# Cross-attention with layer norm, then an int8-quantised gated feed-forward layer

A Trainium2 kernel in raw Bass, and a series of changes to it. Each change is traced through the code, then its result is given.

`prepare` projects keys and values, quantises the feed-forward weights to int8 codes, and transposes them as bf16 on the tensor engine through the three slots of `tp`. `attend` pipelines 16 blocks of 512 tokens over four group slots each: unrolled slots run before and after a `Fori` loop, so one slot handles normalisation, scoring, softmax and output projection of different blocks. `expand` and `contract` then walk the blocks with two buffer halves indexed by `p`, coding activations to int8, casting to bf16 and multiplying. Every engine runs its own stream, and counting semaphores order the hand-overs between them within a phase. `Chain` orders dependent vector instructions by waiting for each stepped instruction's own increment, with a base advanced by `per_turn` inside loops.

## The inputs

The reference program's inputs, by name, type and shape:

~~~text
x: float32 [4, 2048, 512]
ctx_1024: float32 [4, 77, 512]
L0_xattn_Wq: float32 [512, 512]
L0_xattn_Wo: float32 [512, 512]
L0_ffn_clip_x: float32 [1]
L0_ffn_clip_down: float32 [1]
L0_ffn_w_gate: float32 [1408, 512]
L0_ffn_w_up: float32 [1408, 512]
L0_ffn_w_down: float32 [512, 1408]
~~~

## The kernel

This version passes the check below. Parts that the changes do not touch are left out, as marked.

~~~python
from contextlib import ExitStack
import numpy as np
import concourse.bass as bass
from concourse import mybir
P = 128
F32 = mybir.dt.float32
F32R = mybir.dt.float32r
BF16 = mybir.dt.bfloat16
I8 = mybir.dt.int8
ACT = mybir.ActivationFunctionType
ALU = mybir.AluOpType
AX = mybir.AxisListType
RMAX = bass.bass_isa.ReduceOp.max
BATCH, SEQ, D = 4, 2048, 512
KEYS = 77
HEADS = 16
DH = D // HEADS
INNER = 1408
EPS = 1e-5
QMAX = 127.0
KT = D // P
HG = P // DH
GROUPS = D // P
TOK = 512
TT = TOK // P
BLOCKS = BATCH * SEQ // TOK
BPB = SEQ // TOK
TILES = BLOCKS * TT
IT = INNER // P
SM_SCALE = float(DH) ** -0.5
STEPS = 4 * BLOCKS
assert GROUPS == 4 and TT == 4 and BPB % 2 == 0 and BLOCKS % 2 == 0
def after(eng, sem, n, cap=STEPS):
    if isinstance(n, int):
        if n <= 0:
            return
        n = min(n, cap)
    eng.wait_ge(sem, n)
class Chain:
    def __init__(self, eng, sem):
        self.eng, self.sem, self.n, self.base = eng, sem, 0, 0
    def step(self, ins):
        ins.then_inc(self.sem, 1)
        self.n += 1
        self.eng.wait_ge(self.sem, self.base + self.n)
    def enter_loop(self, u, per_turn):
        self.before, self.per = self.base + self.n, per_turn
        self.base, self.n = u * per_turn + self.before, 0
# ... lines 49 to 51 left out
def xattn_ffn(nc, x, ctxT, WqT, WoT, clip_x, clip_down, w_gate, w_up, w_down, ident, negsel, out):
    dram = lambda n, s, dt: nc.dram_tensor(n, s, dt, kind="Internal").ap()
# ... lines 54 to 62 left out
    with ExitStack() as top:
        keep = lambda n, s, dt=F32: top.enter_context(nc.sbuf_tensor(n, s, dt))
# ... lines 65 to 74 left out
        with ExitStack() as ffn:
            keep2 = lambda n, s, dt=F32: ffn.enter_context(nc.sbuf_tensor(n, s, dt))
# ... lines 77 to 88 left out
def prepare(nc, ctxT, WqT, clip_x, clip_down, w_gate, w_up, w_down, ident,
            kbd_d, kt_d, v_d, gu_d, dn_d, id32, id16, wscale, dscale, clips, sig):
    NK = BATCH * KEYS
    with ExitStack() as st:
        sb = lambda n, s, dt=F32: st.enter_context(nc.sbuf_tensor(n, s, dt))
        ps = lambda n, s, dt=F32: st.enter_context(nc.psum_tensor(n, s, dt))
        sem = lambda n: st.enter_context(nc.semaphore(n))
# ... lines 96 to 109 left out
        codeb = sb("p_codeb", [P, 2 * IT, D], BF16)
        codedb = sb("p_codedb", [P, KT, INNER], BF16)
        gut = sb("p_gut", [P, KT, 2 * INNER], BF16)
        dnt = sb("p_dnt", [P, IT, D], BF16)
        esig = sb("p_esig", [P, 2])
        kp = ps("p_kp", [P, 2, 512])
        tp = ps("p_tp", [P, 3, 1024], BF16)
        sp_ = ps("p_sp", [P, 512])
        in_id, in_kv, in_g, in_u, in_d, in_c = (sem("p_in_" + n) for n in ("id", "kv", "g", "u", "d", "c"))
        s_k, s_kev, s_z, s_amax, s_inv, s_code, s_codeb, s_t, s_tev, s_esig, s_diag, s_ds, s_out, s_id, s_own, s_codedb = (
            sem("p_" + n) for n in ("k", "kev", "z", "amax", "inv", "code", "codeb", "t", "tev", "esig", "diag",
                                    "ds", "out", "idc", "own", "codedb"))
        NT = IT + (IT + 1) // 2
        with nc.Block() as block:
            @block.sync
            def _(sp):
                sp.dma_start(wq[:], WqT.rearrange("(k p) d -> p k d", p=P)).then_inc(in_kv, 16)
                sp.dma_start(cx[:], ctxT.rearrange("(k p) n -> p k n", p=P)).then_inc(in_kv, 16)
                sp.dma_start(id32[:], ident).then_inc(in_id, 16)
                sp.dma_start(raw[:, 0:IT], w_gate.rearrange("(t p) d -> p t d", p=P)).then_inc(in_g, 16)
                sp.dma_start(raw[:, IT:], w_up.rearrange("(t p) d -> p t d", p=P)).then_inc(in_u, 16)
                sp.dma_start(rawd[:], w_down.rearrange("(t p) d -> p t d", p=P)).then_inc(in_d, 16)
                sp.dma_start(clips[:, 0:1], clip_x.rearrange("(a b) -> a b", a=1).to_broadcast([P, 1])).then_inc(in_c, 16)
                sp.dma_start(clips[:, 1:2], clip_down.rearrange("(a b) -> a b", a=1).to_broadcast([P, 1])).then_inc(in_c, 16)
                sp.wait_ge(s_kev, GROUPS * 2 + BATCH)
                for b in range(BATCH):
                    sp.dma_start(kbd_d[b], kbd[:, b].rearrange("p g h k -> p (g h k)").bitcast(F32)).then_inc(s_out, 16)
                    sp.dma_start(kt_d[b], kt[:, b].rearrange("p s g k -> p (s g k)").bitcast(F32)).then_inc(s_out, 16)
                    sp.dma_start(v_d[b], v[:, b]).then_inc(s_out, 16)
                sp.wait_ge(s_tev, IT)
                sp.dma_start(gu_d, gut[:].rearrange("p k n -> p (k n)")).then_inc(s_out, 16)
                sp.wait_ge(s_tev, NT)
                sp.dma_start(dn_d, dnt[:].rearrange("p k n -> p (k n)")).then_inc(s_out, 16)
                sp.wait_ge(s_out, 16 * (3 * BATCH + 2))
            @block.gpsimd
            def _(pool):
                nc.gpsimd.memset(ones[:], 1.0).then_inc(s_z, 1)
                for t in range(0, 2 * IT, 2):
                    pool.wait_ge(s_code, t + 2)
                    nc.gpsimd.tensor_copy(codeb[:, t:t + 2], code[:, t:t + 2]).then_inc(s_codeb, 1)
            @block.scalar
            def _(act):
                act.wait_ge(in_c, 32)
                nc.scalar.activation(esig[:], clips[:], ACT.Exp, scale=-1.0).then_inc(s_esig, 1)
                for b in range(BATCH):
                    act.wait_ge(s_k, GROUPS + b + 1)
                    nc.scalar.activation(v[:, b], kp[0:KEYS, (GROUPS + b) % 2], ACT.Copy).then_inc(s_kev, 1)
                act.wait_ge(s_inv, 1)
                for t in range(2 * IT):
                    if t == IT:
                        act.wait_ge(s_inv, 2)
                    nc.scalar.activation(code[:, t], raw[:, t], ACT.Copy, scale=inv[:, t:t + 1]).then_inc(s_code, 1)
                act.wait_ge(s_inv, 3)
                for t in range(KT):
                    nc.scalar.activation(coded[:, t], rawd[:, t], ACT.Copy,
                                         scale=inv[:, 2 * IT + t:2 * IT + t + 1]).then_inc(s_code, 1)
            @block.vector
            def _(dve):
                own = Chain(dve, s_own)
                own.step(nc.vector.memset(kbd[:].rearrange("p b g h k -> p (b g h k)").bitcast(F32), 0.0))
                dve.wait_ge(in_id, 16)
                nc.vector.tensor_copy(id16[:], id32[:]).then_inc(s_id, 1)
                for g in range(GROUPS):
                    dve.wait_ge(s_k, g + 1)
                    src = kp[:, g % 2, 0:NK].rearrange("p (b k) -> p b k", b=BATCH)
                    own.step(nc.vector.tensor_copy(kt[:, :, 0, g], src))
                    for j in range(HG):
                        r = slice(DH * j, DH * j + DH)
                        nc.vector.tensor_copy(kbd[r, :, g, j], kp[r, g % 2, 0:NK].rearrange("p (b k) -> p b k", b=BATCH))
                    nc.vector.tensor_tensor(kt[:, :, 1, g], src, kt[:, :, 0, g].bitcast(F32), ALU.subtract).then_inc(s_kev, 2)
                for n, (lo, hi, src, s_in) in enumerate(((0, IT, raw[:, 0:IT], in_g), (IT, 2 * IT, raw[:, IT:], in_u),
                                                         (2 * IT, 2 * IT + KT, rawd[:], in_d))):
# ... lines 182 to 184 left out
                    own.step(nc.vector.tensor_scalar(sc, amax[:, lo:hi], 1.0 / QMAX, None, ALU.mult))
                    nc.vector.reciprocal(inv[:, lo:hi], sc).then_inc(s_inv, 1)
                for t in range(KT):
                    nc.vector.tensor_scalar(diag[:, t], id32[:], dsc[:, t:t + 1], None, ALU.mult).then_inc(s_diag, 1)
                dve.wait_ge(s_esig, 1)
                own.step(nc.vector.tensor_scalar(esig[:], esig[:], 1.0, None, ALU.add))
                own.step(nc.vector.reciprocal(sig[:], esig[:]))
                for n in range(NT):
                    dve.wait_ge(s_t, n + 1)
                    if n < IT:
                        nc.vector.tensor_copy(gut[:, :, 2 * P * n:2 * P * (n + 1)],
                                              tp[:, n % 3].rearrange("p (k c) -> p k c", k=KT)).then_inc(s_tev, 1)
                    else:
                        a = 2 * (n - IT)
                        w = min(2, IT - a)
                        nc.vector.tensor_copy(dnt[:, a:a + w], tp[:, n % 3, 0:w * D].rearrange("p (k c) -> p k c", c=D)).then_inc(s_tev, 1)
                    if n == 5:
                        dve.wait_ge(s_code, 2 * IT + KT)
                        nc.vector.tensor_copy(codedb[:], coded[:]).then_inc(s_codedb, 1)
                dve.wait_ge(s_ds, 1)
                own.step(nc.vector.tensor_copy(dscale[:], sp_[:]))
            @block.tensor
            def _(pe):
                pe.wait_ge(in_kv, 32)
                for g in range(GROUPS):
                    if g >= 2:
                        pe.wait_ge(s_kev, 2 * (g - 1))
                    for k in range(KT):
                        mm = nc.tensor.matmul(kp[:, g % 2, 0:NK], wq[:, k, P * g:P * (g + 1)], cx[:, k, :],
                                              start=(k == 0), stop=(k == KT - 1))
                    mm.then_inc(s_k, 1)
                for b in range(BATCH):
                    pe.wait_ge(s_kev, 2 * GROUPS if b >= 1 else 2 * (GROUPS - 1))
                    if b >= 2:
                        pe.wait_ge(s_kev, 2 * GROUPS + b - 1)
                    for k in range(KT):
                        mm = nc.tensor.matmul(kp[0:KEYS, b % 2], cx[:, k, KEYS * b:KEYS * (b + 1)], wq[:, k, :],
                                              start=(k == 0), stop=(k == KT - 1))
                    mm.then_inc(s_k, 1)
                pe.wait_ge(s_z, 1)
                pe.wait_ge(s_id, 1)
                for n in range(IT):
                    if n >= 3:
                        pe.wait_ge(s_tev, n - 2)
                    pe.wait_ge(s_codeb, n + 1)
                    for k in range(KT):
                        for c in range(2):
                            mm = nc.tensor.transpose(tp[:, n % 3, 256 * k + P * c:256 * k + P * (c + 1)],
                                                     codeb[:, 2 * n + c, P * k:P * (k + 1)], id16[:])
                    mm.then_inc(s_t, 1)
                pe.wait_ge(s_codedb, 1)
                for n in range(IT, NT):
                    pe.wait_ge(s_tev, n - 2)
                    a = 2 * (n - IT)
                    for c in range(min(2, IT - a)):
                        for k in range(KT):
                            mm = nc.tensor.transpose(tp[:, n % 3, D * c + P * k:D * c + P * (k + 1)],
                                                     codedb[:, k, P * (a + c):P * (a + c + 1)], id16[:])
                    mm.then_inc(s_t, 1)
                pe.wait_ge(s_diag, KT)
                for t in range(KT):
                    mm = nc.tensor.matmul(sp_[:, P * t:P * (t + 1)], ones[:], diag[:, t], start=True, stop=True)
                mm.then_inc(s_ds, 1)
def attend(nc, x_t, WqT, WoT, negsel, kbd_d, kt_d, v_d, x1_d, id32, id16, mom):
    with ExitStack() as st:
        sb = lambda n, s, dt=F32: st.enter_context(nc.sbuf_tensor(n, s, dt))
        ps = lambda n, s, dt=F32: st.enter_context(nc.psum_tensor(n, s, dt))
        sem = lambda n: st.enter_context(nc.semaphore(n))
# ... lines 253 to 267 left out
        mtok = sb("a_mtok", [P, TT, HG, DH], BF16)
        mT = sb("a_mT", [P, TOK], BF16)
        neg32 = sb("a_neg32", [P, GROUPS, KEYS])
        neg = sb("a_neg", [P, GROUPS, KEYS], BF16)
        ones = sb("a_ones", [KEYS, DH])
        bst = sb("a_bst", [P, 6])
        bst1 = sb("a_bst1", [P, 6])
        mv = sb("a_mv", [P, TT, 2])
        mv1 = sb("a_mv1", [P, TT, 4])
        hold = sb("a_hold", [P, 1])
        ve = sb("a_ve", [P, TT])
        me = sb("a_me", [P, TT])
        lnv = sb("a_lnv", [P, TT])
        r0 = sb("a_r0", [P, TT])
        rt = sb("a_rt", [P, TT])
        rs = sb("a_rs", [P, TT])
        nb = sb("a_nb", [P, TT])
        S = ps("a_S", [P, 4, 512])
        Q = ps("a_Q", [P, 512])
        O = ps("a_O", [P, 512])
        A = ps("a_A", [P, 512])
        DN = ps("a_DN", [P, 512])
        OT = O[:].bitcast(BF16)
        xa_in = [[sem(f"a_xa_in{p}{g}") for g in range(TT)] for p in range(2)]
        xr_in = [[sem(f"a_xr_in{p}{g}") for g in range(TT)] for p in range(2)]
        x1_out = [[sem(f"a_x1_out{p}{g}") for g in range(TT)] for p in range(2)]
        kv_in = [sem(f"a_kv_in{p}") for p in range(2)]
        (kbd_in, w_in, c_in, w_split, consts, stat, ve_rdy, r0_rdy, rs_rdy, normed, transposed, xnT_h, xnT_l,
         q_done, qT_h, qT_l, scored, m_scored, maxed, m_split, m_turned, mT_rdy, exped, valued, ln_done,
         rcp_rdy, att_rdy, aT_h, aT_l, projected, x1_rdy, mom_own, own_d, own_a) = (sem("a_" + n) for n in (
             "kbd_in", "w_in", "c_in", "w_split", "consts", "stat", "ve_rdy", "r0_rdy", "rs_rdy", "normed",
             "transposed", "xnT_h", "xnT_l", "q_done", "qT_h", "qT_l", "scored", "m_scored", "maxed", "m_split",
             "m_turned", "mT_rdy", "exped", "valued", "ln_done", "rcp_rdy", "att_rdy", "aT_h", "aT_l",
             "projected", "x1_rdy", "mom_own", "own_d", "own_a"))
        LOOP_FROM = 1
        TURNS = (BLOCKS - 4) // 2
        def valid(c, looped, lag):
            return looped or 0 <= c + lag < BLOCKS
        def run(engine, setup, slot, chain=None, per_turn=0, final=None):
            setup()
            for c in range(-3, LOOP_FROM):
                for g in range(4):
                    slot(0, c, g, False)
            with engine.Fori(0, TURNS) as u:
                if chain:
                    chain.enter_loop(u, per_turn)
                for c in range(LOOP_FROM, LOOP_FROM + 2):
                    for g in range(4):
                        slot(u, c, g, True)
            if chain:
                chain.leave_loop(TURNS)
            for c in range(LOOP_FROM + 2 * TURNS, BLOCKS + 2):
                for g in range(4):
                    slot(0, c, g, False)
            if final:
                final()
        with nc.Block() as block:
            @block.sync
            def _(sp):
                def setup():
                    for g in range(TT):
                        sp.dma_start(xa[:, 0, g], x_t[0, g]).then_inc(xa_in[0][g], 16)
# ... lines 330 to 335 left out
                    sp.dma_start(xr[:, 1], WoT.rearrange("(k p) d -> p k d", p=P)).then_inc(w_in, 16)
                def slot(u, c, g, looped):
                    i = 2 * u + c
                    j = c % 2
# ... lines 340 to 354 left out
                    if valid(c, looped, -1):
                        jj = (c - 1) % 2
                        sp.wait_ge(x1_rdy, 4 * (i - 1) + g + 1)
                        sp.dma_start(x1_d[i - 1, g], xr[:, jj, g]).then_inc(x1_out[jj][g], 16)
                    if g == 3 and valid(c, looped, 2) and c + 2 >= 1:
# ... lines 360 to 362 left out
                def final():
                    for p in range(2):
                        for g in range(TT):
                            sp.wait_ge(x1_out[p][g], 16 * BLOCKS // 2)
                run(sp, setup, slot, final=final)
            @block.gpsimd
            def _(pool):
                nc.gpsimd.memset(ones[:], 1.0).then_inc(consts, 1)
                nc.gpsimd.memset(mtok[:], 0.0).then_inc(consts, 1)
                pool.wait_ge(c_in, 16)
                nc.gpsimd.tensor_copy(neg[:], neg32[:]).then_inc(consts, 1)
            @block.scalar
            def _(act):
                def setup():
                    for n, w in enumerate((wq, wo)):
                        act.wait_ge(w_in, 16 * (n + 1))
                        nc.scalar.activation(w[:, 0], xr[:, n], ACT.Copy).then_inc(w_split, 1)
                def slot(u, c, g, looped):
                    i = 2 * u + c
                    if g == 0 and valid(c, looped, 2):
                        after(act, ve_rdy, i + 3, BLOCKS)
                        nc.scalar.activation(lnv[:], ve[:], ACT.Ln).then_inc(own_a, 1)
                        act.wait_ge(own_a, i + 3)
                        nc.scalar.activation(r0[:], lnv[:], ACT.Exp, scale=-0.5).then_inc(r0_rdy, 1)
                    if valid(c, looped, 1):
                        after(act, q_done, 4 * (i + 1) + g + 1)
                        nc.scalar.activation(qT[:, (c + 1) % 2, 0, g], Q[:], ACT.Copy).then_inc(qT_h, 1)
                    pc, pg = (c, g - 1) if g else (c - 1, 3)
                    pn = 4 * (2 * u + pc) + pg + 1
                    if valid(pc, looped, 0):
# ... lines 393 to 395 left out
                        after(act, att_rdy, pn - 1)
                        nc.scalar.activation(rcp[:], lnd[:], ACT.Exp, scale=-1.0).then_inc(rcp_rdy, 1)
                    if valid(c, looped, 2):
                        if g == 0:
# ... lines 400 to 405 left out
                    if valid(c, looped, 2):
                        act.wait_ge(transposed, 4 * (i + 2) + g + 1)
                        nc.scalar.activation(xnT[:, c % 2, 0, :, P * g:P * (g + 1)],
                                             Q[:].rearrange("p (k t) -> p k t", k=KT), ACT.Copy).then_inc(xnT_h, 1)
                    if valid(pc, looped, 0):
                        act.wait_ge(att_rdy, pn)
                        nc.scalar.activation(aT[:, pc % 2, 0, pg], att[:], ACT.Copy).then_inc(aT_h, 1)
                run(act, setup, slot)
            @block.vector
            def _(dve):
                own = Chain(dve, own_d)
                def setup():
                    for n, w in enumerate((wq, wo)):
                        dve.wait_ge(w_split, 2 * n + 1)
                        nc.vector.tensor_tensor(w[:, 1], xr[:, n], w[:, 0].bitcast(F32), ALU.subtract).then_inc(w_split, 1)
                def slot(u, c, g, looped):
                    i = 2 * u + c
                    pc, pg = (c, g - 1) if g else (c - 1, 3)
                    pi = 2 * u + pc
                    if valid(pc, looped, 1):
                        after(dve, m_scored, 4 * (pi + 1) + pg + 1)
                        ins = nc.vector.tensor_reduce(mx[:, pg], S[:, :, 0:HG * KEYS].rearrange("p t (h k) -> p t h k", h=HG),
                                                      AX.X, ALU.max)
                        ins.then_inc(maxed, 1)
                        if pg == 3:
                            if not looped:
                                dve.wait_ge(consts, 3)
                            after(dve, maxed, 4 * (pi + 2))
                            src = mx[:].rearrange("p g t h -> p t h g")
                            mt = mtok[:].rearrange("p t h (g k) -> p t h g k", k=2)
                            for t in range(TT):
                                own.step(nc.vector.tensor_copy(mt[:, t, :, 0:GROUPS, 0], src[:, t]))
                                ins = nc.vector.tensor_tensor(mt[:, t, :, 0:GROUPS, 1], src[:, t], mt[:, t, :, 0:GROUPS, 0], ALU.subtract)
                            ins.then_inc(m_split, 1)
                    if valid(c, looped, 1):
                        after(dve, qT_h, 4 * (i + 1) + g + 1)
                        j = (c + 1) % 2
                        nc.vector.tensor_tensor(qT[:, j, 1, g], Q[:], qT[:, j, 0, g].bitcast(F32), ALU.subtract).then_inc(qT_l, 1)
                    if g == 0 and valid(c, looped, 0):
                        dve.wait_ge(m_turned, i + 1)
                        nc.vector.tensor_copy(mT[:], OT[:, 0:TOK]).then_inc(mT_rdy, 1)
                    if valid(pc, looped, 0):
                        pn = 4 * pi + pg + 1
                        dve.wait_ge(rcp_rdy, pn)
                        nc.vector.tensor_tensor(att[:], A[:], rcp[:], ALU.mult).then_inc(att_rdy, 1)
                    if g == 0 and valid(c, looped, 2):
                        dve.wait_ge(r0_rdy, i + 3)
                        own.step(nc.vector.tensor_tensor(rt[:], r0[:], r0[:], ALU.mult))
                        own.step(nc.vector.tensor_tensor(rt[:], rt[:], ve[:], ALU.mult))
                        own.step(nc.vector.tensor_scalar(rt[:], rt[:], -0.5, 1.5, ALU.mult, ALU.add))
                        own.step(nc.vector.tensor_tensor(rs[:], rt[:], r0[:], ALU.mult))
                        nc.vector.scalar_tensor_tensor(out=nb[:], in0=me[:], scalar=-1.0, in1=rs[:],
                                                       op0=ALU.mult, op1=ALU.mult).then_inc(rs_rdy, 1)
                    if valid(c, looped, 3):
                        j = (c + 3) % 2
                        dve.wait_ge(xa_in[j][g], 16 * (u + (c + 3) // 2 + 1))
                        own.step(nc.vector.bn_stats(bst[:], xa[:, j, g]))
                    if valid(pc, looped, 0):
                        dve.wait_ge(aT_h, pn)
                        j = pc % 2
                        nc.vector.tensor_tensor(aT[:, j, 1, pg], att[:], aT[:, j, 0, pg].bitcast(F32), ALU.subtract).then_inc(aT_l, 1)
                    if valid(c, looped, 3):
                        own.step(nc.vector.bn_aggr(mv[:, g], bst[:]))
                        if g == 3:
                            nc.vector.tensor_copy(me[:], mv[:, :, 0])
                            nc.vector.tensor_scalar(ve[:], mv[:, :, 1], EPS, None, ALU.add).then_inc(ve_rdy, 1)
                    if valid(c, looped, 2):
                        dve.wait_ge(xnT_h, 4 * (i + 2) + g + 1)
                        j = c % 2
                        dst = slice(P * g, P * (g + 1))
                        nc.vector.tensor_tensor(xnT[:, j, 1, :, dst], Q[:].rearrange("p (k t) -> p k t", k=KT),
                                                xnT[:, j, 0, :, dst].bitcast(F32), ALU.subtract).then_inc(xnT_l, 1)
                    if valid(c, looped, -1):
                        j = (c - 1) % 2
                        dve.wait_ge(projected, 4 * (i - 1) + g + 1)
                        dve.wait_ge(xr_in[j][g], 16 * (u + (c - 1) // 2 + 1))
                        t = xr[:, j, g]
                        nc.vector.memset(hold[:], 0.0)
                        own.step(nc.vector.tensor_tensor_reduce(t, O[:], t, 1.0, -3.0e38, ALU.add, ALU.max, mv1[:, g, 2:3]))
                        own.step(nc.vector.bn_stats(bst1[:], t))
                        nc.vector.tensor_reduce(mv1[:, g, 3:4], t, AX.X, ALU.min)
                        own.step(nc.vector.bn_aggr(mv1[:, g, 0:2], bst1[:]))
                        ins = nc.vector.tensor_copy(mom[:, i - 1, g], mv1[:, g])
                        ins.then_inc(x1_rdy, 1)
                run(dve, setup, slot, chain=own, per_turn=2 * (4 * (2 + 3) + 4 + TT))
            @block.tensor
            def _(pe):
                def setup():
                    pe.wait_ge(consts, 3)
                def slot(u, c, g, looped):
                    i = 2 * u + c
                    if valid(c, looped, 1):
                        j = (c + 1) % 2
                        if not looped:
# ... lines 500 to 542 left out
                    if valid(c, looped, -1):
# ... lines 544 to 551 left out
                        for ap, wp in ((0, 0), (0, 1), (1, 0)):
                            for k in range(KT):
                                mm = nc.tensor.matmul(O[:], aT[:, j, ap, k, P * g:P * (g + 1)], wo[:, wp, k],
                                                      start=(n == 0), stop=(n == 3 * KT - 1))
                                n += 1
                        mm.then_inc(projected, 1)
                    if valid(c, looped, 1):
                        after(pe, exped, 4 * i + g + 1)
# ... lines 560 to 579 left out
def scale_x(nc, gu_d, dn_d, gu, dn, mom, sig, wscale, xmul, xadd, gus):
    with ExitStack() as st:
        sb = lambda n, s: st.enter_context(nc.sbuf_tensor(n, s, F32))
        sem = lambda n: st.enter_context(nc.semaphore(n))
# ... lines 584 to 588 left out
        with nc.Block() as block:
            @block.sync
            def _(sp):
                sp.dma_start(gu[:].rearrange("p k n -> p (k n)"), gu_d).then_inc(w_in, 16)
                sp.dma_start(dn[:].rearrange("p k n -> p (k n)"), dn_d).then_inc(w_in, 16)
                sp.wait_ge(w_in, 32)
            @block.scalar
            def _(act):
                act.wait_ge(s_ve, 1)
                nc.scalar.activation(lnv[:], ve[:], ACT.Ln).then_inc(s_aown, 1)
                act.wait_ge(s_aown, 1)
                nc.scalar.activation(r0[:], lnv[:], ACT.Exp, scale=-0.5).then_inc(s_r0, 1)
            @block.gpsimd
            def _(pool):
                pool.wait_ge(s_tmax, 1)
                nc.gpsimd.partition_all_reduce(gmax[:], tmax[:], P, RMAX).then_inc(s_gmax, 1)
            @block.vector
            def _(dve):
                own = Chain(dve, s_own)
                nc.vector.tensor_scalar(ve[:], var, EPS, None, ALU.add).then_inc(s_ve, 1)
                own.step(nc.vector.tensor_tensor(hi[:], top, mean, ALU.subtract))
                own.step(nc.vector.tensor_tensor(lo[:], mean, low, ALU.subtract))
                own.step(nc.vector.tensor_tensor(hi[:], hi[:], lo[:], ALU.max))
                dve.wait_ge(s_r0, 1)
                own.step(nc.vector.tensor_tensor(rt[:], r0[:], r0[:], ALU.mult))
                own.step(nc.vector.tensor_tensor(rt[:], rt[:], ve[:], ALU.mult))
                own.step(nc.vector.tensor_scalar(rt[:], rt[:], -0.5, 1.5, ALU.mult, ALU.add))
                own.step(nc.vector.tensor_tensor(rs[:], rt[:], r0[:], ALU.mult))
                own.step(nc.vector.tensor_tensor(hi[:], hi[:], rs[:], ALU.mult))
                nc.vector.tensor_reduce(tmax[:], hi[:], AX.X, ALU.max).then_inc(s_tmax, 1)
                dve.wait_ge(s_gmax, 1)
                own.step(nc.vector.tensor_scalar(sx[:], gmax[:], sig[:, 0:1], 1.0 / QMAX, ALU.mult, ALU.mult))
                own.step(nc.vector.reciprocal(inv[:], sx[:]))
                own.step(nc.vector.tensor_scalar(xmul[:], rs[:], inv[:, 0:1], None, ALU.mult))
                own.step(nc.vector.scalar_tensor_tensor(out=xadd[:], in0=mean, scalar=-1.0, in1=xmul[:], op0=ALU.mult, op1=ALU.mult))
                own.step(nc.vector.tensor_scalar(gus[:], wscale[:], sx[:, 0:1], None, ALU.mult))
def expand(nc, x1_d, h_d, gu, xmul, xadd, gus, hmax, id16):
    GU = 3
    with ExitStack() as st:
        sb = lambda n, s, dt=F32: st.enter_context(nc.sbuf_tensor(n, s, dt))
        ps = lambda n, s, dt=F32: st.enter_context(nc.psum_tensor(n, s, dt))
        sem = lambda n: st.enter_context(nc.semaphore(n))
# ... lines 631 to 637 left out
        G = ps("e_G", [P, GU, TOK])
        U = ps("e_U", [P, GU, TOK])
        T = ps("e_T", [P, 2, 2 * TOK], BF16)
# ... lines 641 to 644 left out
        TURNS = BLOCKS // 2
        CHUNKS = ((0, 4), (4, 8), (8, IT))
        def bank_before(t):
            return GU if t >= GU else (IT - max(s for s in range(IT) if s % GU == t % GU)) + t
        with nc.Block() as block:
            @block.sync
            def _(sp):
                for p in range(2):
                    sp.dma_start(x1[:, p], x1_d[p].rearrange("t p d -> p t d")).then_inc(x1_in[p], 16)
                def blk(u, p, more):
                    b = 2 * u + p
                    for lo, hi in CHUNKS:
                        sp.wait_ge(h_rdy, b * IT + hi)
                        sp.dma_start(h_d[b, :, TOK * lo:TOK * hi], h[:, p, lo:hi].rearrange("p t n -> p (t n)")).then_inc(h_out[p], 16)
                    if more:
                        sp.wait_ge(coded, (b + 1) * TT)
                        sp.dma_start(x1[:, p], x1_d[b + 2].rearrange("t p d -> p t d")).then_inc(x1_in[p], 16)
                with sp.Fori(0, TURNS - 1) as u:
                    for p in range(2):
                        blk(u, p, True)
                for p in range(2):
                    blk(TURNS - 1, p, False)
                for p in range(2):
                    sp.wait_ge(h_out[p], 16 * len(CHUNKS) * TURNS)
            @block.scalar
            def _(act):
                def code(u, p, t):
                    b = 2 * u + p
                    if t == 0:
                        act.wait_ge(x1_in[p], 16 * (u + 1))
                        after(act, turned, b - 1, BLOCKS)
                    nc.scalar.activation(c8[:, p, t], x1[:, p, t], ACT.Identity, bias=xadd[:, bass.ds(b * TT + t, 1)],
                                         scale=xmul[:, bass.ds(b * TT + t, 1)]).then_inc(coded, 1)
                    if t == TT - 1:
                        act.wait_ge(coded, (b + 1) * TT)
                        nc.scalar.activation(cb[:, p], c8[:, p], ACT.Copy).then_inc(cast, 1)
                def blk(u, p, more):
                    b = 2 * u + p
                    for t in range(IT):
                        act.wait_ge(gated, b * IT + t + 1)
                        s = (p * IT + t) % 2
                        after(act, h_rdy, b * IT + t - 1, 1 << 30)
                        nc.scalar.activation(sg[:, s], G[:, t % GU], ACT.Silu, scale=gus[:, t:t + 1]).then_inc(silued, 1)
                        if more and 1 <= t <= TT:
                            code(u + p, 1 - p, t - 1)
                for t in range(TT):
                    code(0, 0, t)
                blk(0, 0, True)
                blk(0, 1, True)
                with act.Fori(1, TURNS - 1) as u:
                    for p in range(2):
                        blk(u, p, True)
                blk(TURNS - 1, 0, True)
                blk(TURNS - 1, 1, False)
            @block.vector
            def _(dve):
                def take(u, p):
                    b = 2 * u + p
                    dve.wait_ge(turned, b + 1)
                    for k in range(2):
                        ins = nc.vector.tensor_copy(cT[:, p, 2 * k:2 * k + 2], T[:, k].rearrange("p (a n) -> p a n", a=2))
                    ins.then_inc(cT_rdy, 1)
                def blk(u, p, more):
                    b = 2 * u + p
                    for t in range(IT):
                        dve.wait_ge(silued, b * IT + t + 1)
                        dve.wait_ge(upped, b * IT + t + 1)
                        if t in (0, 4, 8):
                            after(dve, h_out[p], 16 * len(CHUNKS) * u, 1 << 30)
                        s = (p * IT + t) % 2
                        nc.vector.scalar_tensor_tensor(out=h[:, p, t], in0=U[:, t % GU], scalar=gus[:, IT + t:IT + t + 1],
                                                       in1=sg[:, s], op0=ALU.mult, op1=ALU.mult).then_inc(h_rdy, 1)
                        if t > 0:
                            dve.wait_ge(h_rdy, b * IT + t)
                            nc.vector.tensor_reduce(hm[:, p, t - 1:t], h[:, p, t - 1], AX.X, ALU.max, apply_absolute_value=True)
                        if more and t == 8:
                            take(u + p, 1 - p)
                    dve.wait_ge(h_rdy, b * IT + IT)
                    nc.vector.tensor_reduce(hm[:, p, IT - 1:IT], h[:, p, IT - 1], AX.X, ALU.max,
                                            apply_absolute_value=True).then_inc(h_maxed, 1)
                    dve.wait_ge(h_maxed, b + 1)
                    dve.wait_ge(s_acc, b + 1)
                    nc.vector.tensor_tensor(hmax[:], hmax[:], hm[:, p], ALU.max).then_inc(s_acc, 1)
# ... lines 728 to 737 left out
            def _(pe):
                def turn(u, p):
                    b = 2 * u + p
                    pe.wait_ge(cast, b + 1)
                    after(pe, cT_rdy, b, BLOCKS)
                    for k in range(KT):
                        for t in range(TT):
                            mm = nc.tensor.transpose(T[:, k // 2, TOK * (k % 2) + P * t:TOK * (k % 2) + P * (t + 1)],
                                                     cb[:, p, t, P * k:P * (k + 1)], id16[:])
                    mm.then_inc(turned, 1)
                def blk(u, p, more):
                    b = 2 * u + p
                    pe.wait_ge(cT_rdy, b + 1)
                    for t in range(IT):
                        n = b * IT + t - bank_before(t) + 1
                        after(pe, silued, n, 1 << 30)
                        for k in range(KT):
                            mm = nc.tensor.matmul(G[:, t % GU], gu[:, k, P * t:P * (t + 1)], cT[:, p, k], start=(k == 0), stop=(k == KT - 1))
                        mm.then_inc(gated, 1)
                        after(pe, h_rdy, n, 1 << 30)
                        for k in range(KT):
                            mm = nc.tensor.matmul(U[:, t % GU], gu[:, k, INNER + P * t:INNER + P * (t + 1)], cT[:, p, k],
                                                  start=(k == 0), stop=(k == KT - 1))
                        mm.then_inc(upped, 1)
                        if more and t == 7:
                            turn(u + p, 1 - p)
                turn(0, 0)
                blk(0, 0, True)
                blk(0, 1, True)
                with pe.Fori(1, TURNS - 1) as u:
                    for p in range(2):
                        blk(u, p, True)
                blk(TURNS - 1, 0, True)
                blk(TURNS - 1, 1, False)
def scale_h(nc, hmax, sig, dscale, hinv, dns):
    with ExitStack() as st:
        sb = lambda n, s: st.enter_context(nc.sbuf_tensor(n, s, F32))
        sem = lambda n: st.enter_context(nc.semaphore(n))
# ... lines 776 to 779 left out
            def _(pool):
                pool.wait_ge(s_tmax, 1)
                nc.gpsimd.partition_all_reduce(gmax[:], tmax[:], P, RMAX).then_inc(s_gmax, 1)
            @block.vector
            def _(dve):
                own = Chain(dve, s_own)
                nc.vector.tensor_reduce(tmax[:], hmax[:], AX.X, ALU.max).then_inc(s_tmax, 1)
                dve.wait_ge(s_gmax, 1)
                own.step(nc.vector.tensor_scalar(sh[:], gmax[:], sig[:, 1:2], 1.0 / QMAX, ALU.mult, ALU.mult))
                own.step(nc.vector.reciprocal(hinv[:], sh[:]))
                own.step(nc.vector.tensor_scalar(dns[:], dscale[:], sh[:, 0:1], None, ALU.mult))
def contract(nc, h_d, x1_d, out_t, dn, hinv, dns):
    with ExitStack() as st:
        sb = lambda n, s, dt=F32: st.enter_context(nc.sbuf_tensor(n, s, dt))
        ps = lambda n, s, dt=F32: st.enter_context(nc.psum_tensor(n, s, dt))
        sem = lambda n: st.enter_context(nc.semaphore(n))
# ... lines 796 to 800 left out
        Y = ps("c_Y", [P, 2 * TT, D])
# ... lines 802 to 805 left out
        TURNS = BLOCKS // 2
        CH = ((0, 6), (6, IT))
        with nc.Block() as block:
            @block.sync
            def _(sp):
                def load(u, p):
                    b = 2 * u + p
                    sp.dma_start(h[:, p].rearrange("p t n -> p (t n)"), h_d[b]).then_inc(h_in[p], 16)
                load(0, 0)
                load(0, 1)
                with sp.Fori(1, TURNS) as u:
                    for p in range(2):
                        sp.wait_ge(coded, (2 * u + p - 1) * len(CH))
                        load(u, p)
            @block.gpsimd
            def _(pool):
                def blk(u, p, first):
                    b = 2 * u + p
                    if not first:
                        pool.wait_ge(y_out[p], 16 * TT * u)
                    pool.dma_start(x1[:, p], x1_d[b].rearrange("t p d -> p t d")).then_inc(x1_in[p], 16)
                def add(u, p):
                    b = 2 * u + p
                    pool.wait_ge(x1_in[p], 16 * (u + 1))
                    for t in range(TT):
                        pool.wait_ge(scaled, b * TT + t + 1)
                        nc.gpsimd.tensor_tensor(x1[:, p, t], x1[:, p, t], y[:, p, t], ALU.add).then_inc(added, 1)
                blk(0, 0, True)
                blk(0, 1, True)
                add(0, 0)
                add(0, 1)
                with pool.Fori(1, TURNS) as u:
                    for p in range(2):
                        blk(u, p, False)
                    for p in range(2):
                        add(u, p)
            @block.scalar
            def _(act):
                def blk(u, p):
                    b = 2 * u + p
                    act.wait_ge(h_in[p], 16 * (u + 1))
                    after(act, cast, (b - 1) * len(CH), 1 << 30)
                    for lo, hi in CH:
                        nc.scalar.activation(c8[:, p, lo:hi], h[:, p, lo:hi], ACT.Copy, scale=hinv[:, 0:1]).then_inc(coded, 1)
                def store(u, p):
                    b = 2 * u + p
                    for t in range(TT):
                        act.wait_ge(added, b * TT + t + 1)
                        act.dma_start(out_t[b, t], x1[:, p, t]).then_inc(y_out[p], 16)
                blk(0, 0)
                blk(0, 1)
                with act.Fori(1, TURNS) as u:
                    for p in range(2):
                        store(u - 1, p)
                        blk(u, p)
                for p in range(2):
                    store(TURNS - 1, p)
                for p in range(2):
                    act.wait_ge(y_out[p], 16 * TT * TURNS)
# ... lines 865 to 888 left out
            def _(pe):
                def blk(u, p):
                    b = 2 * u + p
                    pe.wait_ge(cast, (b + 1) * len(CH))
                    for t in range(TT):
                        after(pe, scaled, (b - 2) * TT + t + 1, 1 << 30)
                        for k in range(IT):
                            mm = nc.tensor.matmul(Y[:, TT * p + t], cb[:, p, k, P * t:P * (t + 1)], dn[:, k],
                                                  start=(k == 0), stop=(k == IT - 1))
                        mm.then_inc(downed, 1)
                blk(0, 0)
                blk(0, 1)
                with pe.Fori(1, TURNS) as u:
                    for p in range(2):
                        blk(u, p)
def kernel(x, ctx_1024, L0_xattn_Wq, L0_xattn_Wo, L0_ffn_clip_x, L0_ffn_clip_down, L0_ffn_w_gate, L0_ffn_w_up, L0_ffn_w_down):
# ... lines 905 to 918 left out
    args = [nc.dram_tensor(n, a.shape, mybir.dt.from_np(a.dtype), kind="ExternalInput").ap() for n, a in arrays.items()]
    args.append(nc.dram_tensor("out_0", (BATCH, SEQ, D), F32, kind="ExternalOutput").ap())
# ... lines 921 to 924 left out
~~~

## The check

Each version is built for the chip and then run in the instruction-level simulator with its race detector on. The run must end, and the outputs must be finite and agree with the reference within bounds. A version can fail by a data race (a PSUM bank conflict among them), a semaphore race, a deadlock, NaN or inf, wrong values, a read of memory that it has not written, or a refusal by the build. The simulator fills memory that was never written with NaN and refuses most reads of bytes that still belong to an earlier tile.

## Change 1, to the kernel above

~~~diff
--- before.py
+++ after.py
@@ -116,9 +116,9 @@
         tp = ps("p_tp", [P, 3, 1024], BF16)
         sp_ = ps("p_sp", [P, 512])
         in_id, in_kv, in_g, in_u, in_d, in_c = (sem("p_in_" + n) for n in ("id", "kv", "g", "u", "d", "c"))
-        s_k, s_kev, s_z, s_amax, s_inv, s_code, s_codeb, s_t, s_tev, s_esig, s_diag, s_ds, s_out, s_id, s_own, s_codedb = (
+        s_k, s_kev, s_z, s_amax, s_inv, s_code, s_codeb, s_t, s_tev, s_esig, s_diag, s_ds, s_out, s_id, s_own, s_aown = (
             sem("p_" + n) for n in ("k", "kev", "z", "amax", "inv", "code", "codeb", "t", "tev", "esig", "diag",
-                                    "ds", "out", "idc", "own", "codedb"))
+                                    "ds", "out", "idc", "own", "aown"))
         NT = IT + (IT + 1) // 2
         with nc.Block() as block:
             @block.sync
@@ -200,7 +200,8 @@
                         nc.vector.tensor_copy(dnt[:, a:a + w], tp[:, n % 3, 0:w * D].rearrange("p (k c) -> p k c", c=D)).then_inc(s_tev, 1)
                     if n == 5:
                         dve.wait_ge(s_code, 2 * IT + KT)
-                        nc.vector.tensor_copy(codedb[:], coded[:]).then_inc(s_codedb, 1)
+                        own.step(nc.vector.tensor_copy(codedb[:], coded[:]))
+                        nc.vector.tensor_copy(esig[:], sig[:]).then_inc(s_codeb, 1)
                 dve.wait_ge(s_ds, 1)
                 own.step(nc.vector.tensor_copy(dscale[:], sp_[:]))
             @block.tensor
@@ -232,7 +233,7 @@
                             mm = nc.tensor.transpose(tp[:, n % 3, 256 * k + P * c:256 * k + P * (c + 1)],
                                                      codeb[:, 2 * n + c, P * k:P * (k + 1)], id16[:])
                     mm.then_inc(s_t, 1)
-                pe.wait_ge(s_codedb, 1)
+                pe.wait_ge(s_codeb, IT + 1)
                 for n in range(IT, NT):
                     pe.wait_ge(s_tev, n - 2)
                     a = 2 * (n - IT)
@@ -274,7 +275,6 @@
         bst1 = sb("a_bst1", [P, 6])
         mv = sb("a_mv", [P, TT, 2])
         mv1 = sb("a_mv1", [P, TT, 4])
-        hold = sb("a_hold", [P, 1])
         ve = sb("a_ve", [P, TT])
         me = sb("a_me", [P, TT])
         lnv = sb("a_lnv", [P, TT])
@@ -460,15 +460,14 @@
                         j = (c + 3) % 2
                         dve.wait_ge(xa_in[j][g], 16 * (u + (c + 3) // 2 + 1))
                         own.step(nc.vector.bn_stats(bst[:], xa[:, j, g]))
+                        own.step(nc.vector.bn_aggr(mv[:, g], bst[:]))
+                        if g == 3:
+                            nc.vector.tensor_copy(me[:], mv[:, :, 0])
+                            nc.vector.tensor_scalar(ve[:], mv[:, :, 1], EPS, None, ALU.add).then_inc(ve_rdy, 1)
                     if valid(pc, looped, 0):
                         dve.wait_ge(aT_h, pn)
                         j = pc % 2
                         nc.vector.tensor_tensor(aT[:, j, 1, pg], att[:], aT[:, j, 0, pg].bitcast(F32), ALU.subtract).then_inc(aT_l, 1)
-                    if valid(c, looped, 3):
-                        own.step(nc.vector.bn_aggr(mv[:, g], bst[:]))
-                        if g == 3:
-                            nc.vector.tensor_copy(me[:], mv[:, :, 0])
-                            nc.vector.tensor_scalar(ve[:], mv[:, :, 1], EPS, None, ALU.add).then_inc(ve_rdy, 1)
                     if valid(c, looped, 2):
                         dve.wait_ge(xnT_h, 4 * (i + 2) + g + 1)
                         j = c % 2
@@ -480,11 +479,10 @@
                         dve.wait_ge(projected, 4 * (i - 1) + g + 1)
                         dve.wait_ge(xr_in[j][g], 16 * (u + (c - 1) // 2 + 1))
                         t = xr[:, j, g]
-                        nc.vector.memset(hold[:], 0.0)
                         own.step(nc.vector.tensor_tensor_reduce(t, O[:], t, 1.0, -3.0e38, ALU.add, ALU.max, mv1[:, g, 2:3]))
                         own.step(nc.vector.bn_stats(bst1[:], t))
-                        nc.vector.tensor_reduce(mv1[:, g, 3:4], t, AX.X, ALU.min)
-                        own.step(nc.vector.bn_aggr(mv1[:, g, 0:2], bst1[:]))
+                        nc.vector.bn_aggr(mv1[:, g, 0:2], bst1[:])
+                        own.step(nc.vector.tensor_reduce(mv1[:, g, 3:4], t, AX.X, ALU.min))
                         ins = nc.vector.tensor_copy(mom[:, i - 1, g], mv1[:, g])
                         ins.then_inc(x1_rdy, 1)
                 run(dve, setup, slot, chain=own, per_turn=2 * (4 * (2 + 3) + 4 + TT))
@@ -672,12 +670,9 @@
                     b = 2 * u + p
                     if t == 0:
                         act.wait_ge(x1_in[p], 16 * (u + 1))
-                        after(act, turned, b - 1, BLOCKS)
+                        after(act, cast, b - 1, BLOCKS)
                     nc.scalar.activation(c8[:, p, t], x1[:, p, t], ACT.Identity, bias=xadd[:, bass.ds(b * TT + t, 1)],
                                          scale=xmul[:, bass.ds(b * TT + t, 1)]).then_inc(coded, 1)
-                    if t == TT - 1:
-                        act.wait_ge(coded, (b + 1) * TT)
-                        nc.scalar.activation(cb[:, p], c8[:, p], ACT.Copy).then_inc(cast, 1)
                 def blk(u, p, more):
                     b = 2 * u + p
                     for t in range(IT):
@@ -696,6 +691,18 @@
                         blk(u, p, True)
                 blk(TURNS - 1, 0, True)
                 blk(TURNS - 1, 1, False)
+            @block.gpsimd
+            def _(pool):
+                def cst(u, p):
+                    b = 2 * u + p
+                    pool.wait_ge(coded, (b + 1) * TT)
+                    after(pool, turned, b - 1, BLOCKS)
+                    nc.gpsimd.tensor_copy(cb[:, p], c8[:, p]).then_inc(cast, 1)
+                cst(0, 0)
+                cst(0, 1)
+                with pool.Fori(1, TURNS) as u:
+                    for p in range(2):
+                        cst(u, p)
             @block.vector
             def _(dve):
                 def take(u, p):
~~~

The `codedb` handoff moves onto `s_codeb`, statistics instructions in `attend` are reordered and `hold` is dropped, and the cast into `cb` in `expand` moves to GPSIMD. Two things are to be checked: whether `c8` and `cb` are each overwritten only after their last reader finishes, and whether every `s_codeb` wait in `prepare` guarantees that the copies read after it are complete.

In `expand`, `code` for block b refills `c8[:, p]`, last holding block b - 2. It waits for `cast` at b - 1, and `cst` adds one per block when its copy is complete, so block b - 2 has been read. `cst` waits for `turned` at b - 1 before it writes `cb[:, p]`, and `turn` adds that count on its last transpose of block b - 2. Both buffers hold.

In `prepare`, Pool adds 1 to `s_codeb` after each of 11 copies into `codeb`, and the tensor engine's `pe.wait_ge(s_codeb, n + 1)` takes the count as the number of pairs copied. The vector engine now adds 1 as well, at `n == 5`. By then it has seen `s_t` at 6, so waits up to 6 have passed, but the wait for 7 at `n = 6` may be open.

`dve.wait_ge(s_code, 2 * IT + KT)` proves that the scalar engine wrote its codes, and says nothing of Pool's copies. With Pool at 6, the vector increment makes 7, and the transposes read `codeb[:, 12:14]` while Pool's seventh copy is unfinished. The last wait, for 12, needs all increments; the earlier one already races.

Verdict: it fails with a semaphore race.

Result: the version failed with a semaphore race.

~~~text
SemaphoreRace: DVE (I-224) increments semaphore 112:p_codeb from 11 to 12 and is not ordered after PE (I-354)'s wait for it >= 7, which can be met by Pool (I-94) (incremented it to 7) and also by this update: on hardware the wait may pass after either.
~~~

## Change 2, to the kernel above

~~~diff
--- before.py
+++ after.py
@@ -480,11 +480,10 @@
                         dve.wait_ge(projected, 4 * (i - 1) + g + 1)
                         dve.wait_ge(xr_in[j][g], 16 * (u + (c - 1) // 2 + 1))
                         t = xr[:, j, g]
-                        nc.vector.memset(hold[:], 0.0)
                         own.step(nc.vector.tensor_tensor_reduce(t, O[:], t, 1.0, -3.0e38, ALU.add, ALU.max, mv1[:, g, 2:3]))
                         own.step(nc.vector.bn_stats(bst1[:], t))
-                        nc.vector.tensor_reduce(mv1[:, g, 3:4], t, AX.X, ALU.min)
-                        own.step(nc.vector.bn_aggr(mv1[:, g, 0:2], bst1[:]))
+                        nc.vector.bn_aggr(mv1[:, g, 0:2], bst1[:])
+                        own.step(nc.vector.tensor_reduce(mv1[:, g, 3:4], t, AX.X, ALU.min))
                         ins = nc.vector.tensor_copy(mom[:, i - 1, g], mv1[:, g])
                         ins.then_inc(x1_rdy, 1)
                 run(dve, setup, slot, chain=own, per_turn=2 * (4 * (2 + 3) + 4 + TT))
~~~

In `attend`, the `memset` of `hold` is removed, and the `bn_aggr` and minimum `tensor_reduce` that fill `mv1` swap places, with `own.step` now on the `tensor_reduce`. Two things are to be checked: whether the instructions around the removed `memset` are ordered without it, and whether the copy into `mom` starts only after all four columns of `mv1[:, g]` have been written.

The `memset` wrote only `hold`, a [P, 1] buffer, and carried no increment. The `tensor_tensor_reduce` behind it reads `O`, guarded by `dve.wait_ge(projected, 4 * (i - 1) + g + 1)`, and `t`, guarded by the `xr_in` wait; both waits stay in front of it. It also writes `mv1[:, g, 2:3]`, last read by the `mom` copy four slots before. Each slot between holds `own.step` waits on later entries of the vector queue, which the Trainium skill's PSUM page calls strict FIFO. Its order does not rest on the `memset`.

The copy into `mom` reads four columns. Column 2 comes from the first stepped instruction. Columns 0 and 1 come from `bn_aggr`, which starts after the stepped `bn_stats` has filled `bst1`. Column 3 comes from the `tensor_reduce`, whose `own.step` wait stands directly before the copy. `bn_aggr` is one queue entry ahead of that reduce on the vector queue, which the skill's PSUM page calls strict FIFO, so the wait for the reduce's increment covers `bn_aggr` too.

Three steps remain in this branch, so `per_turn` at 2 * (20 + 4 + 4) = 56 still counts a turn correctly.

Verdict: it passes the check.

Result: the version passed the check.

## Change 3, to the kernel above

~~~diff
--- before.py
+++ after.py
@@ -460,15 +460,14 @@
                         j = (c + 3) % 2
                         dve.wait_ge(xa_in[j][g], 16 * (u + (c + 3) // 2 + 1))
                         own.step(nc.vector.bn_stats(bst[:], xa[:, j, g]))
+                        own.step(nc.vector.bn_aggr(mv[:, g], bst[:]))
+                        if g == 3:
+                            nc.vector.tensor_copy(me[:], mv[:, :, 0])
+                            nc.vector.tensor_scalar(ve[:], mv[:, :, 1], EPS, None, ALU.add).then_inc(ve_rdy, 1)
                     if valid(pc, looped, 0):
                         dve.wait_ge(aT_h, pn)
                         j = pc % 2
                         nc.vector.tensor_tensor(aT[:, j, 1, pg], att[:], aT[:, j, 0, pg].bitcast(F32), ALU.subtract).then_inc(aT_l, 1)
-                    if valid(c, looped, 3):
-                        own.step(nc.vector.bn_aggr(mv[:, g], bst[:]))
-                        if g == 3:
-                            nc.vector.tensor_copy(me[:], mv[:, :, 0])
-                            nc.vector.tensor_scalar(ve[:], mv[:, :, 1], EPS, None, ALU.add).then_inc(ve_rdy, 1)
                     if valid(c, looped, 2):
                         dve.wait_ge(xnT_h, 4 * (i + 2) + g + 1)
                         j = c % 2
~~~

In the vector engine's `slot` in `attend`, the `bn_aggr` into `mv` and the updates of `me` and `ve` move ahead of the `aT` subtraction, directly after `bn_stats`. Two things are to be checked: whether `bst` and `mv` are complete when the moved instructions read them, and whether all reads of the previous `me` and `ve` have finished when these are overwritten.

`own.step(nc.vector.bn_stats(bst[:], xa[:, j, g]))` increments `own_d` and waits for that increment, so `bst` is complete when `bn_aggr`, now the next instruction, reads it. `bn_aggr` is stepped too, once in each of the four `g` slots. At `g == 3` all four rows of `mv` have been waited for before `me` and `ve` read `mv[:, :, 0]` and `mv[:, :, 1]`.

The old values, for block i + 2, are read in slot `g == 0` of the same `c`. The scalar engine's `Ln` reads `ve`; its `Exp` starts only after `act.wait_ge(own_a, i + 3)`, and then raises `r0_rdy`. The vector engine waits `r0_rdy` at i + 3 in that slot, so `Ln` has finished. Its own reader of `ve` is stepped. The `nb` instruction reads `me` without a step, but the stepped `bn_stats` follows it on a queue that the Trainium skill's PSUM page calls strict FIFO. Two more slots pass before the overwrite at `g == 3`.

The moved instructions touch neither `att` nor `aT`, the subtraction keeps `dve.wait_ge(aT_h, pn)`, and each `g` still has two steps here for `per_turn`.

Verdict: it passes the check.

Result: the version passed the check.
